# A change to a kernel

A Trainium2 kernel in raw Bass. Each change is traced through the code before it is run; then its result is given, and at the end why.

## The inputs

From the reference program:

~~~python
kernel_name = 'mk_macaron_d2_jaxref_r8_ed6a13'
~~~

The reference program's inputs, by name, type and shape:

~~~text
L0_attn_x: float32 [4, 256, 256]
L0_attn_Wq: float32 [2048, 256]
L0_attn_Wk: float32 [512, 256]
L0_attn_Wv: float32 [512, 256]
L0_attn_Wo: float32 [256, 2048]
L0_ffn_w_gate_up: float32 [2048, 256]
L0_ffn_w_down: float32 [256, 1024]
L1_attn_W_qkv: float32 [768, 256]
L1_attn_W_o: float32 [256, 256]
L1_ffn_gate_w: float32 [8, 256]
L1_ffn_w_gate: float32 [8, 256, 176]
L1_ffn_w_up: float32 [8, 256, 176]
L1_ffn_w_down: float32 [8, 176, 256]
L1_ffn_sw_gate: float32 [256, 704]
L1_ffn_sw_up: float32 [256, 704]
L1_ffn_sw_down: float32 [704, 256]
L1_ffn_shared_gate_w: float32 [256, 1]
~~~

## The kernel

This version passes the check below. Parts that the changes do not touch are left out, as marked.

~~~python
import math
from contextlib import ExitStack
import concourse.bass as bass
from concourse import mybir
P = 128
D = 256
KD = D // P
NB = 4
S = 256
TOK = NB * S
TT = TOK // P
HALF = TOK // 2
TPH = HALF // P
UPH = 2
INTER = 1024
JF = INTER // P
E, I_EXP, I_SH = 8, 176, 704
JM = -(-(E * I_EXP + I_SH) // P)
# ... lines 19 to 25 left out
H1, DH1 = 16, 16
SC1 = DH1 ** -0.5
VC1 = DH1 + 1
NG1 = H1
BLK1 = 3
EPS = 1e-5
SX = 2.0 ** 6
SW = 2.0 ** 10
SH = 2.0 ** 5
SQ = 2.0 ** 4
SP = 2.0 ** 10
SR = 2.0 ** 8
A_N, B_N, C_N, D_N = GLU + D, 4 * D, GLU, D
F32, F16, BF16 = mybir.dt.float32, mybir.dt.float16, mybir.dt.bfloat16
# ... lines 40 to 43 left out
def macaron(nc, x_in, wa_in, wb_in, wc_in, wd_in, wg_in, rope0_in, rope1_in, mask_in, idf_in,
            tri_in, sel_in, out):
    ds = bass.ds
    ctx = ExitStack()
    with ctx:
# ... lines 49 to 52 left out
        WA = sb("WA", [P, A_N * (JF + 1)], F32)
        WB = sb("WB", [P, B_N * (JF + 1)], F32)
# ... lines 55 to 59 left out
        WD16 = WB[:, 0:D_N * 8].bitcast(F16).rearrange("p (c s n) -> p c s n", c=8, s=2)
# ... lines 61 to 63 left out
        XT = sb("XT", [P, 2, KD, TOK], F16)
# ... lines 65 to 69 left out
        T1 = sb("T1", [P, 2, HALF], F32)
        T2 = sb("T2", [P, 2, HALF], F32)
        T3 = sb("T3", [P, HALF], F32)
        NK0 = 2 * KV0 * HALF
        KVR = sb("KVR", [P, NK0 + 2 * TT * KV0 * P], F16)
        KT0 = KVR[:, 0:NK0].rearrange("p (s g t) -> p s g t", s=2, g=KV0)
        V0 = KVR[:, NK0:].rearrange("p (s t n) -> p s t n", s=2, t=TT)
        KZ1 = KVR[:, 0:H1 * HALF].rearrange("p (h t) -> p h t", h=H1)
        QT1 = KVR[:, H1 * HALF:].rearrange("p (h t) -> p h t", t=HALF)
        ARENA = sb("ARENA", [P, 3584], F32)
# ... lines 80 to 84 left out
        QK1 = ARENA[:, 0:2048].bitcast(F16).rearrange("p (a h n) -> p a h n", a=2, h=2 * H1)
# ... lines 86 to 95 left out
        VB1 = WA[:, 0:TT * H1 * VC1].bitcast(F16).rearrange("p (s t h n) -> p s t h n", s=2, t=TT, h=H1)
        O1S = WA[:, 2304:2304 + TT * D].rearrange("p (t n) -> p t n", t=TT)
        ROPE0 = sb("ROPE0", [P, 2, S], F32)
        ROPE1 = sb("ROPE1", [P, 2, 2, DH1], F32)
# ... lines 100 to 108 left out
        PS = ctx.enter_context(nc.psum_tensor("PS", [P, 8, 512], F32))
# ... lines 110 to 123 left out
        turned, turned_hi, turned_lo = sem("turned"), sem("turned_hi"), sem("turned_lo")
# ... lines 125 to 136 left out
        kz_zero, ones_set = sem("kz_zero"), sem("ones_set")
        qk1_in, v1_in, v1_hi, v1_lo = sem("qk1_in"), sem("v1_in"), sem("v1_hi"), sem("v1_lo")
        rope1_mul, rope1_sum, qk1_hi, qk1_lo = (sem(n) for n in ("rope1_mul", "rope1_sum", "qk1_hi", "qk1_lo"))
        qk1_turned, q1_copied, k1_copied = sem("qk1_turned"), sem("q1_copied"), sem("k1_copied")
        scores1, max1_done, shift1_done, shifted1 = (sem(n) for n in ("scores1", "max1_done", "shift1_done", "shifted1"))
        exp1_done, pt1_done, pt1_hi, pt1_lo = (sem(n) for n in ("exp1_done", "pt1_done", "pt1_hi", "pt1_lo"))
        pv1_done, recip1_done, o1_done, proj1_done = (sem(n) for n in ("pv1_done", "recip1_done", "o1_done", "proj1_done"))
        block = ctx.enter_context(nc.Block())
        def after(eng, semaphore, count):
            if not isinstance(count, int) or count > 0:
                eng.wait_ge(semaphore, count)
# ... lines 148 to 154 left out
        ROUTED = [(3, 0), (3, 1), (6, 0), (6, 1)]
        def turn_count(n, u):
            return UPH * TURNS.index((n, u // UPH)) + u % UPH
# ... lines 158 to 161 left out
        def y_ready(eng, phase, u):
# ... lines 163 to 166 left out
            elif phase == 1:
                eng.wait_ge(proj_done, NS0 * hf + NS0 - 1 + u % UPH)
            else:
                eng.wait_ge(proj1_done, u + 1)
# ... lines 171 to 189 left out
        def wait_split(eng, count):
            eng.wait_ge(w_lo, count)
            eng.wait_ge(w_lo_pool, count)
        def splits(f, hf, j):
# ... lines 194 to 199 left out
            if (f, hf) == (1, 1):
                return [split_c(3 * JF + 2 * j, JF + j), split_d(j)]
            if (f, hf) == (2, 0) and isinstance(j, int) and j == 0:
                return [split_c(W_ALL - 1, JM - 1)]
# ... lines 204 to 210 stand in the diff
                side(f, hf, j)
            pairs = (TILES[f] - 1) // 2 - ((f, hf) == (0, 0))
            with eng.Fori((first - 1) // 2, pairs) as pair:
                for e in range(2):
                    step(f, hf, 2 * pair + 1 + e, 1 - e)
            for j in range(2 * pairs + 1, TILES[f]):
                step(f, hf, j, j % 2)
# ... lines 218 to 221 left out
        P0, P1 = H0 // 2, H1 // 4
        N_CONST = 3
        ROUTE_STEPS = 14
        def half_of(q, hf):
# ... lines 226 to 231 stand in the diff
            return 2 * hf + i if i < 2 else 4 + i
        @block.sync
        def _(sp):
            x3 = x_in.rearrange("b (t p) d -> p (b t) d", p=P)
            o3 = out.rearrange("b (t p) d -> p (b t) d", p=P)
            sp.dma_start(X[:, 0:TPH, :], x3[:, 0:TPH, :]).then_inc(dma_x[0], 16)
            sp.dma_start(WA[:, A_N:2 * A_N], wa_in[:, 0:A_N]).then_inc(dma_a[0], 16)
            sp.dma_start(WA[:, 2 * A_N:3 * A_N], wa_in[:, A_N:2 * A_N]).then_inc(dma_a[1], 16)
            sp.dma_start(X[:, TPH:, :], x3[:, TPH:, :]).then_inc(dma_x[1], 16)
# ... lines 241 to 253 left out
        def _(pool):
            pl = nc.gpsimd
            pl.memset(ZERO[:, :], 0.0).then_inc(zeroed, 1)
            pl.memset(NHALF[:, :], -0.5).then_inc(zeroed, 1)
            pl.memset(LNSP[:, :], math.log(SP)).then_inc(zeroed, 1)
            pl.memset(SEL[:, :], 0.0).then_inc(zeroed, 1)
            pl.memset(CMB[:, :, :], 0.0).then_inc(zeroed, 1)
            pl.memset(SWT[:, :], SW).then_inc(zeroed, 1)
            pool.wait_ge(zeroed, 6)
            pl.dma_start(SEL[0:32, :], sel_in).then_inc(dma_sel, 16)
            def turn(n, hf):
                for u in range(UPH * hf, UPH * hf + UPH):
                    c = norm_count(n, u)
                    pool.wait_ge(bn_done, 2 * c + 2)
                    pl.tensor_scalar(RSTD[:, u, 0, :], MV[:, u, :, 1], SX ** -2, EPS * SX ** -2,
                                     ALU.mult, ALU.add).then_inc(var_scaled, 1)
                    pool.wait_ge(var_scaled, c + 1)
                    pl.tensor_tensor(RSTD[:, u, 1, :], RSTD[:, u, 0, :], NHALF[:, :],
                                     ALU.pow).then_inc(rstd_done, 1)
# ... lines 273 to 278 left out
            def glu_step(f, hf, j, a):
                for x in splits(f, hf, j):
                    split(*x)
            def glu_side(f, hf, j):
                if j == 0:
                    turn(*HOSTED[f, hf])
            def rope_sine(r, a):
                pool.wait_ge(rope_swap, 2 * r + 2)
                t2 = T2[:, a, :].rearrange("p (b t) -> p b t", b=2)
                pl.tensor_tensor(t2, t2, ROPE0[:, 1:2, :].broadcast_to([P, 2, S]), ALU.mult).then_inc(rope_sin, 1)
            def rope_add(r, a):
                pool.wait_ge(rope_cos, r + 1)
                pool.wait_ge(rope_sin, r + 1)
                pl.tensor_tensor(T1[:, a, :], T1[:, a, :], T2[:, a, :], ALU.add).then_inc(rope_sum, 1)
            def step0(hf, p, x):
# ... lines 294 to 302 left out
                pl.tensor_tensor(pr, pr, rs.broadcast_to([P, 2, S]), ALU.mult).then_inc(norm_done, 1)
                if x % 2 and more:
                    rope_sine(r + 2 + x // 2, x // 2)
            def attention0(hf, n, th):
                for i in range(KV0 + 2):
                    rope_sine(RU * hf + i, i % 2)
                    rope_add(RU * hf + i, i % 2)
                    if i == (3 if hf else 2):
                        turn(n, th)
                for x in range(4):
                    step0(hf, 0, x)
                with pool.Fori(1, P0 - 1) as p:
                    for x in range(4):
# ... lines 316 to 338 stand in the diff
            run_glu(pool, 0, 0, glu_step, glu_side)
            run_glu(pool, 0, 1, glu_step, glu_side)
            pool.wait_ge(dma_const, 16 * N_CONST)
            attention0(0, 1, 1)
            attention0(1, 2, 0)
            run_glu(pool, 1, 0, glu_step, glu_side)
            run_glu(pool, 1, 1, glu_step, glu_side)
            run_glu(pool, 2, 0, glu_step, lambda f, hf, j: None)
            pool.wait_ge(proj_done, 2 * NS0)
            pool.wait_ge(w_lo_pool, W_ALL)
            k6 = KZ1.rearrange("p (h e) t -> p h e t", e=2)
            pl.memset(k6[P // 2:, :, 0, :], 0.0).then_inc(kz_zero, 1)
            pool.wait_ge(kz_zero, 1)
            pl.memset(k6[0:P // 2, :, 1, :], 0.0).then_inc(kz_zero, 1)
            pool.wait_ge(kz_zero, 2)
            pool.wait_ge(down_done, STEPS[2])
            pl.memset(VB1[:, 0, :, :, DH1:], 1.0).then_inc(ones_set, 1)
            pool.wait_ge(ones_set, 1)
            pl.memset(VB1[:, 1, :, :, DH1:], 0.0).then_inc(ones_set, 1)
# ... lines 358 to 365 stand in the diff
            sc = nc.scalar
            act.dma_start(IDF[:, :], idf_in).then_inc(dma_id, 16)
            act.dma_start(WGR[:, :, :], wg_in).then_inc(dma_wg, 16)
            act.dma_start(T3[:, 0:P], mask_in).then_inc(dma_mask, 16)
            for dst, src in ((ROPE0, rope0_in), (ROPE1, rope1_in), (TRI, tri_in)):
                act.dma_start(dst.ap(), src).then_inc(dma_const, 16)
            def split(c, raw, hi, lo, back):
                after(act, w_lo, c - back + 1)
                after(act, w_lo_pool, c - back + 1)
                sc.activation(hi, raw, ACT.Copy, scale=SW).then_inc(w_hi, 1)
            def turn_high(n, hf):
                for u in range(UPH * hf, UPH * hf + UPH):
                    act.wait_ge(turned, turn_count(n, u) + 1)
                    sc.activation(XT[:, 0, :, u * S:(u + 1) * S],
                                  PS[:, u, :].rearrange("p (k t) -> p k t", k=KD), ACT.Copy).then_inc(turned_hi, 1)
            def routing(n, hf):
                m = ROUTED.index((n, hf))
                act.wait_ge(route, ROUTE_STEPS * m + 2)
                sc.activation(RE[:, 1, :, 0:E], RE[:, 0, :, 0:E], ACT.Exp).then_inc(route_act, 1)
                sc.activation(RE[:, 1, :, E:GATES], RL[:, :, E:GATES], ACT.Tanh, scale=0.5).then_inc(route_act, 1)
            def glu_step(f, hf, j, a):
# ... lines 387 to 391 left out
                sc.activation(T1[:, 0, :], PS[:, GATE[a], :], ACT.Tanh, scale=0.5 / (SX * SW)).then_inc(tanh_done, 1)
# ... lines 393 to 399 left out
                sc.activation(HH[:, a, 0, :], T3[:, :], ACT.Copy).then_inc(hid_hi, 1)
            def glu_side(f, hf, j):
# ... lines 402 to 441 left out
            def attention0(hf, n, th):
                r = RU * hf
                def value_high(i):
                    t = TPH * hf + i
                    act.wait_ge(v_in, t + 1)
                    sc.activation(V0[:, 0, t, :], PS[:, value_bank(hf, i), :], ACT.Copy,
                                  scale=SQ / (SX * SW)).then_inc(v_hi, 1)
# ... lines 449 to 464 left out
                turn_high(n, th)
# ... lines 466 to 468 left out
                    step0(hf, 0, x)
                with act.Fori(1, P0 - 1) as p:
                    for x in range(4):
# ... lines 472 to 488 stand in the diff
                    after(act, pv1_done, g - 3)
                    for i in range(2):
                        act.wait_ge(pt1_done, 2 * g - 3 + i)
                        sc.activation(pt1_part(q % 2, 0, i), PS[:, 6 + i, 0:BLK1 * P], ACT.Copy).then_inc(pt1_hi, 1)
                if lagged(p, q, 0, P1):
                    act.wait_ge(shifted1, g + 1)
                    bank = 4 if q % 2 else 2 * hf
                    sc.activation(PR1[:, q % 2, :].rearrange("p (b n) -> p b n", b=2),
# ... lines 497 to 525 stand in the diff
                step1(hf, P1, 0)
                step1(hf, P1, 1)
                turn_high(5, hf)
            act.wait_ge(dma_a[0], 16)
            split(*split_a(0))
            turn_high(0, 0)
            act.wait_ge(dma_wg, 16)
            sc.activation(WGS[:, 0, :, :], WGR[:, :, :], ACT.Copy, scale=SW).then_inc(wg_hi, 1)
            act.wait_ge(dma_a[1], 16)
            split(*split_a(1))
            run_glu(act, 0, 0, glu_step, glu_side)
            act.wait_ge(dma_b[0], 16)
            run_glu(act, 0, 1, glu_step, glu_side)
# ... lines 539 to 542 left out
                step0(1, P0, x)
            act.wait_ge(dma_c[0], 16)
            run_glu(act, 1, 0, glu_step, glu_side)
            act.wait_ge(dma_c[1], 16)
# ... lines 547 to 553 stand in the diff
            run_glu(act, 3, 1, glu_step, glu_side)
        @block.vector
        def _(dve):
            v = nc.vector
            def split(c, raw, hi, lo, back):
                dve.wait_ge(w_hi, c + 1)
                v.scalar_tensor_tensor(share(lo, 0), share(raw, 0), SW, share(hi, 0), ALU.mult,
                                       ALU.subtract).then_inc(w_lo, 1)
            def add_phase(phase, u):
                y_ready(dve, phase, u)
                v.scalar_tensor_tensor(X[:, 2 * u:2 * u + 2, :], y_tiles(u), Y_SCALE[phase],
                                       X[:, 2 * u:2 * u + 2, :], ALU.mult, ALU.add).then_inc(x_sum, 1)
            def turn_stats(n, hf, units=range(UPH)):
                phase = n - 1 if n < 5 else 4
                for u in (UPH * hf + i for i in units):
                    c = norm_count(n, u)
                    if n:
                        add_phase(phase, u)
                        dve.wait_ge(x_sum, phase * NB + u + 1)
                    else:
                        dve.wait_ge(dma_x[hf], 16)
                    for t in range(2):
                        v.bn_stats(BST[:, u, t, :], X[:, 2 * u + t, :]).then_inc(bn_half, 1)
                    dve.wait_ge(bn_half, 2 * c + 2)
                    for t in range(2):
                        v.bn_aggr(MV[:, u, t, :], BST[:, u, t, :]).then_inc(bn_done, 1)
            def turn_norm(n, hf):
                for u in range(UPH * hf, UPH * hf + UPH):
                    dve.wait_ge(rstd_done, norm_count(n, u) + 1)
                    for t in range(2):
                        v.tensor_scalar(XN[:, u % 2, t, :], X[:, 2 * u + t, :], MV[:, u, t, 0:1],
                                        RSTD[:, u, 1, t:t + 1], ALU.subtract, ALU.mult).then_inc(xn_done, 1)
            def turn_low(n, hf):
                for u in range(UPH * hf, UPH * hf + UPH):
                    dve.wait_ge(turned_hi, turn_count(n, u) + 1)
                    v.tensor_tensor(XT[:, 1, :, u * S:(u + 1) * S], PS[:, u, :].rearrange("p (k t) -> p k t", k=KD),
                                    XT[:, 0, :, u * S:(u + 1) * S], ALU.subtract).then_inc(turned_lo, 1)
# ... lines 591 to 627 left out
            def routing_turned(n, hf):
                dve.wait_ge(cmb_turned, ROUTED.index((n, hf)) + 1)
                v.tensor_copy(CBT[:, hf, :], PS[:, 2 * hf + 1, 0:HALF // 2].bitcast(F16)).then_inc(cbt_done, 1)
            def glu_step(f, hf, j, a):
# ... lines 632 to 634 left out
                v.scalar_tensor_tensor(T2[:, 0, :], T1[:, 0, :], 1.0, PS[:, GATE[a], :], ALU.add,
                                       ALU.mult).then_inc(gated, 1)
# ... lines 637 to 639 left out
                scale = 0.5 * SH / (SX * SW) ** 2 / (1 if f < 2 else SR)
                v.scalar_tensor_tensor(T3[:, :], T2[:, 0, :], scale, PS[:, UP, :], ALU.mult,
                                       ALU.mult).then_inc(up_mul, 1)
                if f >= 2:
                    dve.wait_ge(comb_done, st - STEPS[2] + 1)
                    dve.wait_ge(up_mul, st + 1)
                    v.tensor_tensor(T3[:, :], T3[:, :], PS[:, COMB, :], ALU.mult).then_inc(comb_mul, 1)
# ... lines 647 to 649 left out
                v.tensor_tensor(HH[:, a, 1, :], T3[:, :], HH[:, a, 0, :], ALU.subtract).then_inc(hid_lo, 1)
            def glu_side(f, hf, j):
# ... lines 652 to 654 left out
                        add_phase(5, 0)
                        add_phase(5, 1)
                    return
                if j < 3:
# ... lines 659 to 666 stand in the diff
                dve.wait_ge(rope_swap, 2 * r + 2)
                after(dve, rope_lo, r - 1)
                v.tensor_tensor(T1[:, a, :].rearrange("p (b t) -> p b t", b=2),
                                PS[:, bank, :].rearrange("p (b t) -> p b t", b=2),
                                ROPE0[:, 0:1, :].broadcast_to([P, 2, S]), ALU.mult).then_inc(rope_cos, 1)
            def rope_low(r, a, lo, hi):
                dve.wait_ge(rope_hi, r + 1)
                v.tensor_tensor(lo, T1[:, a, :], hi, ALU.subtract).then_inc(rope_lo, 1)
            def step0(hf, p, x):
                st, r = NS0 * hf + 4 * p + x, RU * hf + KV0 + 2 * p
                more, before = not (isinstance(p, int) and p >= P0 - 1), not (isinstance(p, int) and p in (0, P0))
                if lagged(p, x, 0, P0):
# ... lines 679 to 683 left out
                    v.tensor_scalar(ST[:, x % 2, 1, :], ST[:, x % 2, 0, :], -SC0 / SQ ** 2, None,
                                    ALU.mult).then_inc(shift_done, 1)
# ... lines 686 to 693 left out
                if lagged(p, x, 2, P0):
                    dve.wait_ge(pt_hi, st - 1)
                    bank = odd_bank(hf) + 1 if x % 2 else 6
                    v.scalar_tensor_tensor(PT0[:, x % 2, 1, :], PS[:, bank, :], SP, PT0[:, x % 2, 0, :], ALU.mult,
                                           ALU.subtract).then_inc(pt_lo, 1)
# ... lines 699 to 701 left out
                if lagged(p, x, 3, P0):
                    dve.wait_ge(ot_hi, st - 2)
                    v.scalar_tensor_tensor(OT0[:, 1 - x % 2, 1, :], PS[:, OB, 0:S], 1 / SP, OT0[:, 1 - x % 2, 0, :],
                                           ALU.mult, ALU.subtract).then_inc(ot_lo, 1)
            def attention0(hf, n, th):
                r = RU * hf
                def value_low(i):
                    t = TPH * hf + i
                    dve.wait_ge(v_hi, t + 1)
                    v.scalar_tensor_tensor(V0[:, 1, t, :], PS[:, value_bank(hf, i), :], SQ / (SX * SW),
                                           V0[:, 0, t, :], ALU.mult, ALU.subtract).then_inc(v_lo, 1)
# ... lines 713 to 730 left out
                turn_low(n, th)
                for i in range(2):
                    rope_low(r + KV0 + i, i, QT0[:, i, 1, :], QT0[:, i, 0, :])
                for x in range(4):
                    step0(hf, 0, x)
                with dve.Fori(1, P0 - 1) as p:
                    for x in range(4):
# ... lines 738 to 751 stand in the diff
                if lagged(p, q, 0, P1):
                    dve.wait_ge(scores1, g + 1)
                    bank = 4 if a else 2 * hf
                    for qt, cols in ((0, slice(0, P)), (1, slice(P, 3 * P))):
                        v.tensor_reduce(ST[:, a, qt, :], PS[:, bank:bank + 2, cols], AX.X,
                                        ALU.max).then_inc(max1_done, 1)
                if lagged(p, q, 0, P1):
                    dve.wait_ge(max1_done, 2 * g + 2)
                    v.tensor_scalar(MB1[:, a, :], ST[:, a, 0:2, :].rearrange("p q b -> p (q b)"), -1.0, None,
                                    ALU.mult).then_inc(shift1_done, 1)
                if item := lagged(p, q, 3, P1):
# ... lines 763 to 765 left out
                    dve.wait_ge(pv1_done, g - 2)
                    v.reciprocal(r1, o[:, :, DH1:VC1]).then_inc(recip1_done, 1)
                if lagged(p, q, 2, P1):
                    for i in range(2):
                        dve.wait_ge(pt1_hi, 2 * g - 3 + i)
                        v.tensor_tensor(pt1_part(a, 1, i), PS[:, 6 + i, 0:BLK1 * P], pt1_part(a, 0, i),
                                        ALU.subtract).then_inc(pt1_lo, 1)
                if item:
                    dve.wait_ge(recip1_done, g - 2)
# ... lines 775 to 813 stand in the diff
                for q in range(3):
                    step1(hf, P1, q)
                turn_low(5, hf)
            dve.wait_ge(dma_id, 16)
            v.tensor_copy(IDH[:, :], IDF[:, :]).then_inc(narrowed, 1)
            v.tensor_copy(IDB[:, :], IDF[:, :]).then_inc(narrowed, 1)
            turn_stats(0, 0)
            split(*split_a(0))
            turn_norm(0, 0)
            dve.wait_ge(dma_mask, 16)
            v.tensor_copy(MASK[:, :], T3[:, 0:P]).then_inc(narrowed, 1)
            turn_low(0, 0)
            dve.wait_ge(narrowed, 3)
            dve.wait_ge(wg_hi, 1)
            v.scalar_tensor_tensor(WGS[:, 1, :, :], WGR[:, :, :], SW, WGS[:, 0, :, :], ALU.mult,
                                   ALU.subtract).then_inc(wg_lo, 1)
            split(*split_a(1))
            glu(0, 0)
            glu(0, 1)
            dve.wait_ge(dma_const, 16 * N_CONST)
            attention0(0, 1, 1)
            attention0(1, 2, 0)
            for x in range(3):
                step0(1, P0, x)
# ... lines 838 to 844 stand in the diff
            glu(3, 1)
            for u in range(UPH, NB):
                add_phase(5, u)
        @block.tensor
        def _(pe):
            te = nc.tensor
            def product(dst, left, right, first=True, last=True):
                for n, (a, b) in enumerate(PASSES):
                    ins = te.matmul(dst, left(a), right(b), start=first and n == 0, stop=last and n == 2,
                                    skip_group_check=True)
                return ins
            def turn(n, hf):
                for u in range(UPH * hf, UPH * hf + UPH):
                    if n == 5:
                        pe.wait_ge(o1_done, NG1 * (hf + 1))
                    else:
                        pe.wait_ge(xn_done, 2 * norm_count(n, u) + 2)
                    for t in range(2):
                        for k in range(KD):
                            src = O1S[:, 2 * u + t, k * P:(k + 1) * P] if n == 5 else XN[:, u % 2, t, k * P:(k + 1) * P]
                            ins = te.transpose(PS[:, u, k * S + t * P:k * S + (t + 1) * P], src, IDF[:, :])
                    ins.then_inc(turned, 1)
# ... lines 867 to 869 left out
            def route_logits(n, hf):
                pe.wait_ge(turned_lo, turn_count(n, UPH * hf + 1) + 1)
                if (n, hf) == (3, 0):
                    pe.wait_ge(wg_lo, 1)
                for t in range(TPH):
                    tok = slice((TPH * hf + t) * P, (TPH * hf + t + 1) * P)
# ... lines 876 to 892 left out
            def last_down(f, hf):
                j = TILES[f] - 1
                down(f, hf, j, j % 2, steps_before(f, hf) + j)
            def glu(f, hf, tail):
                w, n = weights(f), GLU_TURN[f]
                tok = slice(hf * HALF, (hf + 1) * HALF)
                def step(f, hf, j, a):
                    st = steps_before(f, hf) + j
                    start = isinstance(j, int) and j == 0
                    if start:
                        pe.wait_ge(turned_lo, turn_count(n, UPH * hf + 1) + 1)
                    if (f, hf) == (0, 0):
                        wait_split(pe, j + 1)
                    if (f, hf) == (2, 0) and isinstance(j, int) and j in (0, 4):
                        wait_split(pe, W_ALL if j else W_ALL - 1)
                    after(pe, gated, st if start else st - 1)
                    for k in range(KD):
                        ins = product(PS[:, GATE[a], :], lambda s: w[:, j, s, k * P:(k + 1) * P],
                                      lambda s: XT[:, s, k, tok], k == 0, k == KD - 1)
                    ins.then_inc(gate_done, 1)
                    if start:
                        tail[0]()
                    after(pe, up_mul, st)
                    for k in range(KD):
                        ins = product(PS[:, UP, :], lambda s: w[:, j, s, D + k * P:D + (k + 1) * P],
                                      lambda s: XT[:, s, k, tok], k == 0, k == KD - 1)
                    ins.then_inc(up_done, 1)
                    if f >= 2:
                        if start:
                            pe.wait_ge(cbt_done, ROUTED.index((n, hf)) + 1)
                        after(pe, comb_mul, st - STEPS[2])
                        te.matmul(PS[:, COMB, :], SEL[:, ds(j * P, P)], CBT[:, hf, :], start=True,
                                  stop=True).then_inc(comb_done, 1)
                    if start:
                        tail[1]()
                        clear(hf)
                    else:
                        down(f, hf, j - 1, 1 - a, st - 1)
                def side(f, hf, j):
                    t = HOSTED[f, hf]
                    if t and j == 2:
# ... lines 934 to 940 stand in the diff
                pe.wait_ge(rope_cos, read)
                for k in range(KD):
                    ins = product(PS[:, bank, :], lambda s: WB16[:, h, s, k * P:(k + 1) * P],
                                  lambda s: XT[:, s, k, hf * HALF:(hf + 1) * HALF], k == 0, k == KD - 1)
# ... lines 945 to 989 left out
            def attention0(hf, n, th):
                r = RU * hf
                tok = slice(hf * HALF, (hf + 1) * HALF)
# ... lines 993 to 999 left out
                pe.wait_ge(turned_lo, turn_count(1, UPH * hf + 1) + 1)
# ... lines 1001 to 1018 left out
                turn(n, th)
                pe.wait_ge(v_lo, TPH * (hf + 1))
                clear(hf)
                pe.wait_ge(turned_lo, turn_count(n, UPH * th + 1) + 1)
                for x in range(4):
                    step0(hf, 0, x)
                with pe.Fori(1, P0 - 1) as p:
                    for x in range(4):
# ... lines 1027 to 1042 stand in the diff
                for i in range(2):
                    for qt, c0 in ((0, 0), (1, P)):
                        te.matmul(PS[:, bank + i, c0:c0 + (qt + 1) * P],
                                  QT1[:, 2 * p + q // 2, i * S + qt * P:i * S + (qt + 1) * P],
                                  KZ1[:, 4 * p + q, i * S:i * S + (qt + 1) * P], start=qt == 0, stop=False,
# ... lines 1048 to 1051 left out
            def step1(hf, p, q):
                g = NG1 * hf + 4 * p + q
# ... lines 1054 to 1063 left out
                if item := lagged(p, q, 3, P1):
# ... lines 1065 to 1074 left out
                    ins.then_inc(pv1_done, 1)
# ... lines 1076 to 1079 left out
                if lagged(p, q, 0, P1):
                    pe.wait_ge(shift1_done, g + 1)
                    for i in range(2):
                        for qt, c0 in ((0, 0), (1, P)):
                            n = (qt + 1) * P
                            ins = te.matmul(PS[:, bank + i, c0:c0 + n], IDB[:, :],
                                            MB1[:, a, 2 * qt + i:2 * qt + i + 1].broadcast_to([P, n]),
# ... lines 1087 to 1124 stand in the diff
                        step1(hf, p, q)
                for q in range(4):
                    step1(hf, P1 - 1, q)
                for q in range(3):
                    step1(hf, P1, q)
                turn(5, hf)
                for u in range(UPH * hf, UPH * hf + UPH):
                    pe.wait_ge(turned_lo, turn_count(5, u) + 1)
                    for t in range(2):
                        for k in range(KD):
                            ins = product(y_tiles(u)[:, t, :], lambda s: XT[:, s, k, (2 * u + t) * P:(2 * u + t + 1) * P],
                                          lambda s: WD16[:, 6 + k, s, :], k == 0, k == KD - 1)
# ... lines 1137 to 1162 left out
def _pack(np, t):
    def feats(w):
        return np.stack([w[:P], w[P:]], axis=1)
    def glu(gate, up, down):
        n = -(-gate.shape[1] // P) * P
        g, u, d = np.zeros((D, n), np.float32), np.zeros((D, n), np.float32), np.zeros((n, D), np.float32)
        g[:, :gate.shape[1]], u[:, :gate.shape[1]], d[:gate.shape[1]] = gate, up, down
        return [np.concatenate([feats(g[:, c:c + P]).reshape(P, D), feats(u[:, c:c + P]).reshape(P, D),
                                d[c:c + P]], axis=1) for c in range(0, n, P)]
# ... lines 1172 to 1179 left out
    side = lambda n, s: np.concatenate([t["L1_ffn_w_" + n].transpose(1, 0, 2).reshape(D, E * I_EXP), t["L1_ffn_sw_" + s]], axis=1)
# ... lines 1181 to 1187 left out
def _tables(np):
    f = np.float32
    scale = f(SQ / (SX * SW))
# ... lines 1191 to 1224 left out
~~~

## The check

Each version is built for the chip and then run in the instruction-level simulator with its race detector on. The run must end, and the outputs must be finite and agree with the reference within bounds. A version can fail by a data race, a semaphore race, a deadlock, NaN or inf, wrong values, a read of memory that it has not written, or a refusal by the build. The simulator fills memory that was never written with NaN and refuses most reads of bytes that still belong to an earlier tile.

## Change 1, to the kernel above

~~~diff
--- before.py
+++ after.py
@@ -204,7 +204,20 @@
             return []
         HOSTED = {(0, 0): (0, 1), (0, 1): (1, 0), (1, 0): (2, 1), (1, 1): (3, 0), (2, 0): (3, 1),
                   (2, 1): (4, 0), (3, 0): (6, 1), (3, 1): None}
-        def run_glu(eng, f, hf, step, side):
+        def run_glu(eng, f, hf, step, side, tile=None):
+            if (f, hf) == (2, 1):
+                for j in range(3):
+                    step(f, hf, j, j % 2)
+                    side(f, hf, j)
+                with eng.Fori(0, TPH // 2) as b:
+                    for e in range(2):
+                        for x in range(3):
+                            tile(2 * b + e, e, x)
+                            step(f, hf, 3 + 6 * b + 3 * e + x, (1 + e + x) % 2)
+                        tile(2 * b + e, e, 3)
+                for j in range(3 + 3 * TPH, JM):
+                    step(f, hf, j, j % 2)
+                return
             first = 5 if HOSTED[f, hf] in ROUTED else 3
             for j in range(first):
                 step(f, hf, j, j % 2)
@@ -226,6 +239,14 @@
             return slice(hf * HALF, (hf + 1) * HALF)
         def odd_bank(hf):
             return 2 * (1 - hf)
+        def qk_bank(hf, i):
+            return 2 + i % 2 if hf else 0
+        def v_bank(hf, i):
+            return 4 + i % 2 if hf else 1
+        def turned_bank(hf):
+            return 6 if hf else 0
+        def place(hf, i):
+            return i % 2 if hf else 1
         def pt1_part(a, s, i):
             return PT1[:, a, s, i * BLK1 * P:(i + 1) * BLK1 * P]
         def value_bank(hf, i):
@@ -316,23 +337,17 @@
                         step0(hf, p, x)
                 for x in range(4):
                     step0(hf, P0 - 1, x)
-            def attention1(hf, n, th):
-                for i in range(TPH):
-                    t, a = TPH * hf + i, i % 2
-                    pool.wait_ge(rope1_mul, 3 * t + 3)
-                    after(pool, qk1_hi, 2 * t)
-                    after(pool, qk1_lo, 2 * t)
-                    pl.tensor_tensor(T3[:, :], T1[:, a, :], T2[:, a, :], ALU.add).then_inc(rope1_sum, 1)
-                    t4 = T3[:, :].rearrange("p (h o n) -> p h o n", o=1, n=DH1)
-                    pool.wait_ge(qk1_hi, 2 * t + 2)
-                    q4 = QK1[:, a, 0:H1, :].rearrange("p h (c s n) -> p h c s n", c=2, s=2)
-                    k4 = QK1[:, a, H1:, :].rearrange("p h (s c n) -> p h s c n", c=2, s=2)
-                    pl.tensor_tensor(q4[:, :, :, 1, :], t4[:, 0:H1].broadcast_to([P, H1, 2, DH1]),
-                                     q4[:, :, :, 0, :], ALU.subtract).then_inc(qk1_lo, 1)
-                    pl.tensor_tensor(k4[:, :, 1, :, :], t4[:, H1:].broadcast_to([P, H1, 2, DH1]),
-                                     k4[:, :, 0, :, :], ALU.subtract).then_inc(qk1_lo, 1)
-                    if i == 1:
-                        turn(n, th)
+            def tile1(hf, t, a):
+                pool.wait_ge(rope1_mul, 3 * t + 3)
+                pl.tensor_tensor(T1[:, a, :], T1[:, a, :], T2[:, a, :], ALU.add).then_inc(rope1_sum, 1)
+                t4 = T1[:, a, :].rearrange("p (h o n) -> p h o n", o=1, n=DH1)
+                pool.wait_ge(qk1_hi, 2 * t + 2)
+                q4 = QK1[:, a, 0:H1, :].rearrange("p h (c s n) -> p h c s n", c=2, s=2)
+                k4 = QK1[:, a, H1:, :].rearrange("p h (s c n) -> p h s c n", c=2, s=2)
+                pl.tensor_tensor(q4[:, :, :, 1, :], t4[:, 0:H1].broadcast_to([P, H1, 2, DH1]),
+                                 q4[:, :, :, 0, :], ALU.subtract).then_inc(qk1_lo, 1)
+                pl.tensor_tensor(k4[:, :, 1, :, :], t4[:, H1:].broadcast_to([P, H1, 2, DH1]),
+                                 k4[:, :, 0, :, :], ALU.subtract).then_inc(qk1_lo, 1)
             turn(0, 0)
             split(*split_a(0))
             split(*split_a(1))
@@ -358,8 +373,13 @@
             pool.wait_ge(ones_set, 2)
             turn(3, 1)
             turn(4, 0)
-            attention1(0, 4, 1)
-            attention1(1, 6, 0)
+            with pool.Fori(0, TPH) as t:
+                tile1(0, t, place(0, 0))
+            turn(4, 1)
+            for i in range(TPH):
+                tile1(1, TPH + i, place(1, i))
+                if i == 1:
+                    turn(6, 0)
             turn(6, 1)
         @block.scalar
         def _(act):
@@ -472,17 +492,34 @@
                         step0(hf, p, x)
                 for x in range(4):
                     step0(hf, P0 - 1, x)
-            def copies1(hf, i):
-                t = TPH * hf + i
+            def values1_high(hf, i, t):
+                act.wait_ge(v1_in, t + 1)
+                sc.activation(VB1[:, 0, t, :, 0:DH1], PS[:, v_bank(hf, i), 0:D].rearrange("p (h n) -> p h n", n=DH1),
+                              ACT.Copy, scale=SQ / (SX * SW)).then_inc(v1_hi, 1)
+            def qk1_high(hf, t, a):
+                act.wait_ge(rope1_sum, t + 1)
+                t4 = T1[:, a, :].rearrange("p (h o n) -> p h o n", o=1, n=DH1)
+                q4 = QK1[:, a, 0:H1, :].rearrange("p h (c s n) -> p h c s n", c=2, s=2)
+                k4 = QK1[:, a, H1:, :].rearrange("p h (s c n) -> p h s c n", c=2, s=2)
+                sc.activation(q4[:, :, :, 0, :], t4[:, 0:H1].broadcast_to([P, H1, 2, DH1]),
+                              ACT.Copy).then_inc(qk1_hi, 1)
+                sc.activation(k4[:, :, 0, :, :], t4[:, H1:].broadcast_to([P, H1, 2, DH1]),
+                              ACT.Copy).then_inc(qk1_hi, 1)
+            def copies1(hf, i, t):
                 act.wait_ge(qk1_turned, t + 1)
-                q = PS[:, 6, :].bitcast(F16).rearrange("p (h t) -> p h t", t=P)
-                k = PS[P // 2:, 7, :].bitcast(F16).rearrange("p (h t) -> p h t", t=P)
-                after(act, pv1_done, NG1 * hf)
-                sc.activation(QT1[:, :, i * P:(i + 1) * P], q, ACT.Copy).then_inc(q1_copied, 1)
-                act.wait_ge(kz_zero, 2)
+                q = PS[:, turned_bank(hf), :].bitcast(F16).rearrange("p (h t) -> p h t", t=P)
+                k = PS[P // 2:, turned_bank(hf) + 1, :].bitcast(F16).rearrange("p (h t) -> p h t", t=P)
+                sc.activation(QT1[:, :, ds(i * P, P)], q, ACT.Copy).then_inc(q1_copied, 1)
                 act.wait_ge(k1_copied, t + 1)
-                sc.activation(KZ1.rearrange("p (h e) t -> p h e t", e=2)[P // 2:, :, 1, i * P:(i + 1) * P], k,
+                sc.activation(KZ1.rearrange("p (h e) t -> p h e t", e=2)[P // 2:, :, 1, ds(i * P, P)], k,
                               ACT.Copy).then_inc(q1_copied, 1)
+            def tile1(t, e, x):
+                if x == 0:
+                    values1_high(0, e, t)
+                if x == 1:
+                    qk1_high(0, t, place(0, e))
+                if x == 2:
+                    copies1(0, t, t)
             def step1(hf, p, q):
                 g = NG1 * hf + 4 * p + q
                 if lagged(p, q, 2, P1):
@@ -497,29 +534,24 @@
                                   PS[:, bank:bank + 2, 0:384], ACT.Exp, bias=LNSP[:, :],
                                   scale=SC1 / SQ ** 2).then_inc(exp1_done, 1)
             def attention1(hf, n, th):
-                for i in range(TPH):
-                    t, a = TPH * hf + i, i % 2
-                    act.wait_ge(v1_in, t + 1)
-                    sc.activation(VB1[:, 0, t, :, 0:DH1], PS[:, 4 + a, 0:D].rearrange("p (h n) -> p h n", n=DH1),
-                                  ACT.Copy, scale=SQ / (SX * SW)).then_inc(v1_hi, 1)
-                    act.wait_ge(rope1_sum, t + 1)
-                    if i >= 2:
-                        act.wait_ge(qk1_turned, t - 1)
-                    t4 = T3[:, :].rearrange("p (h o n) -> p h o n", o=1, n=DH1)
-                    q4 = QK1[:, a, 0:H1, :].rearrange("p h (c s n) -> p h c s n", c=2, s=2)
-                    k4 = QK1[:, a, H1:, :].rearrange("p h (s c n) -> p h s c n", c=2, s=2)
-                    sc.activation(q4[:, :, :, 0, :], t4[:, 0:H1].broadcast_to([P, H1, 2, DH1]),
-                                  ACT.Copy).then_inc(qk1_hi, 1)
-                    sc.activation(k4[:, :, 0, :, :], t4[:, H1:].broadcast_to([P, H1, 2, DH1]),
-                                  ACT.Copy).then_inc(qk1_hi, 1)
-                    if i:
-                        copies1(hf, i - 1)
-                copies1(hf, TPH - 1)
-                turn_high(n, th)
-                if (n, th) in ROUTED:
+                if hf:
+                    for i in range(TPH):
+                        t = TPH + i
+                        values1_high(hf, i, t)
+                        if i >= 2:
+                            act.wait_ge(qk1_turned, t - 1)
+                        qk1_high(hf, t, place(hf, i))
+                        if i == 1:
+                            act.wait_ge(pv1_done, NG1)
+                        if i:
+                            copies1(hf, i - 1, t - 1)
+                    copies1(hf, TPH - 1, TT - 1)
+                    turn_high(n, th)
                     routing(n, th)
                 for q in range(4):
                     step1(hf, 0, q)
+                    if q == 2 and hf == 0:
+                        turn_high(n, th)
                 with act.Fori(1, P1) as p:
                     for q in range(4):
                         step1(hf, p, q)
@@ -547,7 +579,8 @@
             act.wait_ge(dma_d, 16)
             run_glu(act, 1, 1, glu_step, glu_side)
             run_glu(act, 2, 0, glu_step, glu_side)
-            run_glu(act, 2, 1, glu_step, glu_side)
+            act.wait_ge(kz_zero, 2)
+            run_glu(act, 2, 1, glu_step, glu_side, tile1)
             attention1(0, 4, 1)
             attention1(1, 6, 0)
             run_glu(act, 3, 0, glu_step, glu_side)
@@ -659,8 +692,8 @@
                     (turn_stats, turn_norm, turn_low)[j](*t)
                 if t in ROUTED and j >= 3:
                     (routing_ranks, routing_weights)[j - 3](*t)
-            def glu(f, hf):
-                run_glu(dve, f, hf, glu_step, glu_side)
+            def glu(f, hf, tile=None):
+                run_glu(dve, f, hf, glu_step, glu_side, tile)
                 if HOSTED[f, hf] in ROUTED:
                     routing_turned(*HOSTED[f, hf])
             def rope_cosine(r, bank, a):
@@ -738,14 +771,34 @@
                         step0(hf, p, x)
                 for x in range(4):
                     step0(hf, P0 - 1, x)
-            def copies1(hf, i):
-                t = TPH * hf + i
+            def rotate1(hf, i, t):
+                a = place(hf, i)
+                dve.wait_ge(qk1_in, t + 1)
+                ps = PS[:, qk_bank(hf, i), :]
+                p2, t2 = (x.rearrange("p (h n e) -> p h n e", n=DH1 // 2, e=2) for x in (ps, T2[:, a, :]))
+                sn = ROPE1[:, i % 2:i % 2 + 1, 1, :].rearrange("p o (n e) -> p o n e", e=2)
+                v.tensor_tensor(T1[:, a, :].rearrange("p (h n) -> p h n", n=DH1), ps.rearrange("p (h n) -> p h n", n=DH1),
+                                ROPE1[:, i % 2:i % 2 + 1, 0, :].broadcast_to([P, 2 * H1, DH1]),
+                                ALU.mult).then_inc(rope1_mul, 1)
+                for e in range(2):
+                    v.tensor_tensor(t2[:, :, :, e], p2[:, :, :, 1 - e],
+                                    sn[:, :, :, e].broadcast_to([P, 2 * H1, DH1 // 2]),
+                                    ALU.mult).then_inc(rope1_mul, 1)
+                dve.wait_ge(v1_hi, t + 1)
+                v.scalar_tensor_tensor(VB1[:, 1, t, :, 0:DH1],
+                                       PS[:, v_bank(hf, i), 0:D].rearrange("p (h n) -> p h n", n=DH1),
+                                       SQ / (SX * SW), VB1[:, 0, t, :, 0:DH1], ALU.mult,
+                                       ALU.subtract).then_inc(v1_lo, 1)
+            def copies1(hf, i, t):
                 dve.wait_ge(qk1_turned, t + 1)
-                dve.wait_ge(kz_zero, 2)
-                after(dve, pv1_done, NG1 * hf)
-                k = PS[0:P // 2, 7, :].bitcast(F16).rearrange("p (h t) -> p h t", t=P)
-                v.tensor_copy(KZ1.rearrange("p (h e) t -> p h e t", e=2)[0:P // 2, :, 0, i * P:(i + 1) * P],
+                k = PS[0:P // 2, turned_bank(hf) + 1, :].bitcast(F16).rearrange("p (h t) -> p h t", t=P)
+                v.tensor_copy(KZ1.rearrange("p (h e) t -> p h e t", e=2)[0:P // 2, :, 0, ds(i * P, P)],
                               k).then_inc(k1_copied, 1)
+            def tile1(t, e, x):
+                if x == 0:
+                    rotate1(0, e, t)
+                if x == 2:
+                    copies1(0, t, t)
             def step1(hf, p, q):
                 g = NG1 * hf + 4 * p + q
                 a = q % 2
@@ -775,39 +828,28 @@
                     v.tensor_tensor(O1S[:, TPH * hf:TPH * hf + 4, ds((4 * item[0] + item[1]) * DH1, DH1)],
                                     o[:, :, 0:DH1], r1.broadcast_to([P, 4, DH1]), ALU.mult).then_inc(o1_done, 1)
             def attention1(hf, n, th):
-                for i in range(TPH):
-                    t, a = TPH * hf + i, i % 2
-                    dve.wait_ge(qk1_in, t + 1)
-                    after(dve, rope1_sum, t - 1)
-                    ps = PS[:, 2 * hf + a, :]
-                    p2, t2 = (x.rearrange("p (h n e) -> p h n e", n=DH1 // 2, e=2) for x in (ps, T2[:, a, :]))
-                    sn = ROPE1[:, a:a + 1, 1, :].rearrange("p o (n e) -> p o n e", e=2)
-                    v.tensor_tensor(T1[:, a, :].rearrange("p (h n) -> p h n", n=DH1),
-                                    ps.rearrange("p (h n) -> p h n", n=DH1),
-                                    ROPE1[:, a:a + 1, 0, :].broadcast_to([P, 2 * H1, DH1]),
-                                    ALU.mult).then_inc(rope1_mul, 1)
-                    for e in range(2):
-                        v.tensor_tensor(t2[:, :, :, e], p2[:, :, :, 1 - e],
-                                        sn[:, :, :, e].broadcast_to([P, 2 * H1, DH1 // 2]),
-                                        ALU.mult).then_inc(rope1_mul, 1)
-                    dve.wait_ge(v1_hi, t + 1)
-                    v.scalar_tensor_tensor(VB1[:, 1, t, :, 0:DH1], PS[:, 4 + a, 0:D].rearrange("p (h n) -> p h n", n=DH1),
-                                           SQ / (SX * SW), VB1[:, 0, t, :, 0:DH1], ALU.mult,
-                                           ALU.subtract).then_inc(v1_lo, 1)
-                    if i:
-                        copies1(hf, i - 1)
-                    if i == 0:
-                        turn_stats(n, th)
-                    if i == 2:
-                        turn_norm(n, th)
-                copies1(hf, TPH - 1)
-                turn_low(n, th)
-                if (n, th) in ROUTED:
+                if hf:
+                    for i in range(TPH):
+                        t = TPH + i
+                        dve.wait_ge(qk1_lo, 2 * t - 2)
+                        rotate1(hf, i, t)
+                        if i == 1:
+                            dve.wait_ge(pv1_done, NG1)
+                        if i:
+                            copies1(hf, i - 1, t - 1)
+                        if i == 0:
+                            turn_stats(n, th)
+                        if i == 2:
+                            turn_norm(n, th)
+                    copies1(hf, TPH - 1, TT - 1)
+                    turn_low(n, th)
                     routing_ranks(n, th)
                     routing_weights(n, th)
                     routing_turned(n, th)
                 for q in range(4):
                     step1(hf, 0, q)
+                    if hf == 0 and q < 3:
+                        (turn_stats, turn_norm, turn_low)[q](n, th)
                 with dve.Fori(1, P1) as p:
                     for q in range(4):
                         step1(hf, p, q)
@@ -838,7 +880,8 @@
             glu(1, 0)
             glu(1, 1)
             glu(2, 0)
-            glu(2, 1)
+            dve.wait_ge(kz_zero, 2)
+            glu(2, 1, tile1)
             attention1(0, 4, 1)
             attention1(1, 6, 0)
             glu(3, 0)
@@ -934,7 +977,7 @@
                         turn(*t)
                     if t in ROUTED and j == 3:
                         route_logits(*t)
-                run_glu(pe, f, hf, step, side)
+                run_glu(pe, f, hf, step, side, tile1)
                 if HOSTED[f, hf] in ROUTED:
                     route_turn(*HOSTED[f, hf])
             def queries(hf, h, bank, r, read):
@@ -1027,16 +1070,35 @@
                         step0(hf, p, x)
                 for x in range(4):
                     step0(hf, P0 - 1, x)
-            def turn_qk(hf, i):
-                t, a = TPH * hf + i, i % 2
+            def project1(hf, i, t):
+                for k in range(KD):
+                    ins = product(PS[:, qk_bank(hf, i), :].rearrange("p (c n) -> p c n", c=2),
+                                  lambda s: XT[:, s, k, ds(t * P, P)], lambda s: WD16[:, 3 * k:3 * k + 2, s, :],
+                                  k == 0, k == KD - 1)
+                ins.then_inc(qk1_in, 1)
+                if hf and i >= 2:
+                    pe.wait_ge(v1_lo, t - 1)
+                for k in range(KD):
+                    ins = product(PS[:, v_bank(hf, i), 0:D], lambda s: XT[:, s, k, ds(t * P, P)],
+                                  lambda s: WD16[:, 3 * k + 2, s, :], k == 0, k == KD - 1)
+                ins.then_inc(v1_in, 1)
+            def turn_qk(hf, t, a):
                 pe.wait_ge(qk1_lo, 2 * t + 2)
-                after(pe, q1_copied, 2 * t)
                 for x in range(H1):
                     src = QK1[:, a, :, :].rearrange("p h n -> p (h n)")[:, x * P:(x + 1) * P]
-                    dst = PS[:, 6 if x < H1 // 2 else 7, :].bitcast(F16)
+                    dst = PS[:, turned_bank(hf) + x // (H1 // 2), :].bitcast(F16)
                     y = x % (H1 // 2)
                     ins = te.transpose(dst[:, y * P:(y + 1) * P], src, IDH[:, :])
                 ins.then_inc(qk1_turned, 1)
+            def tile1(t, e, x):
+                if x == 0:
+                    pe.wait_ge(turned_lo, turn_count(4, 1) + 1)
+                    project1(0, e, t)
+                if x == 2:
+                    pe.wait_ge(v1_lo, t + 1)
+                    turn_qk(0, t, place(0, e))
+                if x == 3:
+                    pe.wait_ge(q1_copied, 2 * t + 2)
             def scores_of(hf, p, q):
                 bank = 4 if q % 2 else 2 * hf
                 after(pe, exp1_done, NG1 * hf + 4 * p + q - 1)
@@ -1087,38 +1149,31 @@
                                             start=False, stop=qt == 1, skip_group_check=True)
                     ins.then_inc(shifted1, 1)
             def attention1(hf, n, th):
-                pe.wait_ge(turned_lo, turn_count(4, UPH * hf + 1) + 1)
-                for i in range(TPH):
-                    t, a = TPH * hf + i, i % 2
-                    tok = slice(t * P, (t + 1) * P)
-                    if i >= 2:
-                        pe.wait_ge(rope1_mul, 3 * t - 3)
-                    for k in range(KD):
-                        ins = product(PS[:, 2 * hf + a, :].rearrange("p (c n) -> p c n", c=2),
-                                      lambda s: XT[:, s, k, tok], lambda s: WD16[:, 3 * k:3 * k + 2, s, :],
-                                      k == 0, k == KD - 1)
-                    ins.then_inc(qk1_in, 1)
-                    if (hf, i) == (0, 0):
-                        last_down(2, 1)
-                    if i >= 2:
-                        pe.wait_ge(v1_lo, t - 1)
-                    for k in range(KD):
-                        ins = product(PS[:, 4 + a, 0:D], lambda s: XT[:, s, k, tok],
-                                      lambda s: WD16[:, 3 * k + 2, s, :], k == 0, k == KD - 1)
-                    ins.then_inc(v1_in, 1)
-                    if i:
-                        turn_qk(hf, i - 1)
-                turn_qk(hf, TPH - 1)
-                turn(n, th)
-                pe.wait_ge(turned_lo, turn_count(n, UPH * th + 1) + 1)
-                if (n, th) in ROUTED:
+                if hf:
+                    pe.wait_ge(turned_lo, turn_count(4, UPH + 1) + 1)
+                    for i in range(TPH):
+                        t = TPH + i
+                        if i >= 2:
+                            pe.wait_ge(rope1_mul, 3 * t - 3)
+                        project1(hf, i, t)
+                        if i:
+                            after(pe, q1_copied, 2 * t - 2)
+                            turn_qk(hf, t - 1, place(hf, i - 1))
+                    pe.wait_ge(q1_copied, 2 * TT - 2)
+                    turn_qk(hf, TT - 1, place(hf, TPH - 1))
+                    turn(n, th)
                     route_logits(n, th)
                     route_turn(n, th)
                     pe.wait_ge(cbt_done, ROUTED.index((n, th)) + 1)
+                else:
+                    last_down(2, 1)
                 pe.wait_ge(ones_set, 2)
                 pe.wait_ge(q1_copied, 2 * TPH * (hf + 1))
                 scores_of(hf, 0, 0)
                 for q in range(4):
+                    if q == 3 and hf == 0:
+                        turn(n, th)
+                        pe.wait_ge(turned_lo, turn_count(n, UPH * th + 1) + 1)
                     step1(hf, 0, q)
                 with pe.Fori(1, P1 - 1) as p:
                     for q in range(4):
~~~

### Trace

1. The diff, hunk by hunk.
- `run_glu` gains `tile`. GLU (2,1) becomes 3 unrolled steps, then `Fori(0, TPH // 2)` with six steps and two tiles per trip, then `range(3 + 3 * TPH, JM)`.
- Helpers: `qk_bank` (0 for half 0), `v_bank` (1), `turned_bank` (0 and 1), `place` (1).
- Pool: `tile1` sums in place in T1 instead of T3, and runs in `Fori(0, TPH)` before `turn(4, 1)`.
- Scalar: `values1_high`, `qk1_high`, `copies1`, `tile1`. `turn_high(4,1)` moves after `step1` q=2, and `kz_zero` is waited once.
- Vector: `rotate1`, `copies1`, `tile1`. The stats, norm and low stages of (4,1) follow q=0, 1, 2.
- Tensor: `project1`, `turn_qk`, `tile1`. `last_down(2, 1)` opens attention1(0), and `turn(4,1)` comes before q=3.

2. Step cover. JM = ceil((8*176+704)/128) = ceil(16.5) = 17. Unrolled j = 0..2. With b=0, e=0, x=0..2, j = 3,4,5; e=1 gives 6,7,8; b=1 gives 9..14; the tail is `range(15, 17)`. Parity is `(1 + e + x) % 2`: j=3 gives 1, j=6 gives 0, j=14 (e=1, x=2) gives 0. All match j%2, and `last_down` uses j=16, a=0. Tiles are t = 2b+e = 0..3. ROPE1 is picked by `i % 2` with i=e, which is t%2. The cover is exact.

3. Are banks 0 and 1 free in the loop? Half 1's turn and y units are u=2,3, so GLU (2,1) accumulates in banks 2 and 3, as `turn` with `PS[:, u, :]` suggests. Hosted `turn(4,0)` uses banks 0 and 1 and ends with `turn_low` at side j=2. `pe.wait_ge(turned_lo, turn_count(4, 1) + 1)` precedes `project1`. A `start` flag clears only its own bank's bits, so the y sums in other banks survive (the Trainium skill's PSUM page). GATE, UP and COMB have hidden definitions; four remaining banks fit them.

4. Bank reuse within tile t. `project1` writes bank 0 (512 columns) and bank 1. Vector reads bank 0 after `qk1_in`, scalar reads bank 1 after `v1_in`, and vector reads bank 1 after `v1_hi`. Could `turn_qk` overwrite them early? It waits `v1_lo >= t+1` and `qk1_lo >= 2t+2`; the latter follows `rope1_sum`, which follows `rope1_mul >= 3t+3`. Both reads are over. Next tile: x=3 waits `q1_copied >= 2t+2` (t=0: 2; t=3: 8). Scalar's second copy follows `k1_copied >= t+1`, so vector's bank 1 read is also over. No collision remains.

5. SBUF scratch, one slot a=1. GLU uses T1[:,0], T2[:,0] and T3; the tile uses T1[:,1] and T2[:,1], and T3 is no longer shared. Does `rotate1` of t+1 overwrite T1[:,1] while Pool or scalar reads it? Vector first passed `qk1_turned >= t+1`, which needs `qk1_lo` 2t+2, which needs `qk1_hi` 2t+2. All readers are done. QK1 slot 1: scalar rewrites it only after its own `qk1_turned` wait in `copies1`. Pool reads back its in-place T1 after `qk1_hi`, itself after `rope1_sum`, so the same-engine read after write has a semaphore. QK1 slot 1 is ARENA words 1024..2047; HH's address is left out, so its separation cannot be shown here.

6. Half 1 slots alternate. Vector waits `qk1_lo >= 2t-2`: t=4 needs 6; t=5 (slot 1) needs 8, which is all of tile 3; t=6 (slot 0) needs 10, which is tile 4; t=7 needs 12, tile 5. The same wait covers T2. QK1 rewrites at i>=2 wait `qk1_turned >= t-1`: t=6 needs 5, tile 4's turn. At t=5, slot 1's last turn is tile 3, already observed by scalar. This closes.

7. KZ1, QT1 and VB1 are now written during GLU (2,1). Could QT1's part of KVR still hold V0? GLU (3,x) follows attention1 and no split follows (2,0), so weights in VB1's part of WA would already be ruined by the old placement. Attention0 tensors were finished before kz's `proj_done >= 2 * NS0`. Zeroing is met by `wait_ge(kz_zero, 2)` on both writers ahead of the GLU. Pool reaches those memsets without anything from GLU (2,1), so that wait cannot lock. VB1's ones and zeros precede Pool's `turn(4, 0)`, whose rstd feeds the turn that gates `project1`; values therefore follow them. WD16 is covered by `wait_split(pe, W_ALL)` at (2,0) j=4.

8. Deadlock in the loop. For t=0: PE projects, then issues j=3 and j=4. Scalar passes `v1_in`, j=3, then waits `rope1_sum`, which needs vector's x=0 and Pool only. Vector's `v1_hi` wait is met before scalar's j=3. PE's x=2 needs scalar's x=1, which comes before scalar's j=4. Scalar and vector at x=2 need `qk1_turned`, after PE's j=4, whose down of j=3 needs only finished work. PE's j=5 needs hidden work of j=4, already done before x=2. PE's x=3 needs the two copies, which lie before the others' j=5. No cycle, and b=1 repeats it with counts shifted. Pool's loop waits `rope1_mul` 3, 6, 9, 12 and `qk1_hi` 2, 4, 6, 8.

9. Deadlock around `turn(4,1)`. Vector: q0, stats, q1, norm, q2, low. Pool reaches `turn(4,1)` once tile 3 is done. PE after q2 waits `xn_done`, after vector's q1. Scalar's `turn_high` follows its q2, which needs PE's q2 shift and vector's q2 shift; neither needs the turn. Vector's q2 needs `pt1_hi` 1 and 2, issued by scalar in q2 before its exp. `turned_lo` then frees PE's q3. It closes.

10. Banks in the first attention steps. Scores use 0,1 and 4,5, with transposes read from 6 and 7. Banks 2 and 3 hold y until `add_phase`, then the turn; the lag-3 value product first runs at q=3, after the `turned_lo` wait. Score writes to banks 0 and 1 wait `q1_copied >= 8`. `last_down` before scores lies behind the final hidden values, so GATE and UP readers are finished. Its down also precedes `turn_high`'s new XT half 1.
   XN is written at vector's q=1 beside live PR1/PT1; their addresses are left out, so no overlap is shown.

11. Half 1 PE waits. `turn_qk(t-1)` waits `q1_copied >= 2t-2`: t=5 needs 8, t=7 needs 12; the last needs 14, tiles 0..6. `pv1_done >= 16` stands on both copiers at i=1, ahead of the first overwrite of KZ1 and QT1. Turn order (4,1), (5,0), (6,0) is unchanged, so `turn_count` and `norm_count` hold.

12. Build legality. Dynamic `ds(i * P, P)` slices step only within free dimensions. Outputs to PSUM are matmuls or transposes, and Pool touches only SBUF. Transposes write eight 128-wide fp16 blocks per bank, 2 KiB exactly. PE's `tile1` is bound before `glu` is called.

13. Weighing. No printed line shows a fault. The riskiest new access is the next tile's `project1` writing banks 0 and 1 over the transposed q and k; `pe.wait_ge(q1_copied, 2 * t + 2)` closes it. A remaining doubt is the hidden addresses (HH against QK1 slot 1, XN against PR1/PT1). The forecast is a pass.

Verdict before the run: it passes the check (chance of passing: 82 in 100).

### Result

The version passed the check.

## Why change 1 passed

A near version produced NaN or inf:

~~~text
NonfiniteError: XT has 10605 nonfinite elements, 16.18194580078125%
~~~

From that version to this one:

~~~diff
--- before.py
+++ after.py
@@ -1093,4 +1093,5 @@
             def tile1(t, e, x):
                 if x == 0:
+                    pe.wait_ge(turned_lo, turn_count(4, 1) + 1)
                     project1(0, e, t)
                 if x == 2:
~~~

The riskiest place is the start of tile 0. `qk_bank` and `v_bank` put half 0's projections in banks 0 and 1, where the hosted `turn(4, 0)` has just left its transposes in `PS[:, u, :]`. On PE, the old attention1 opened with a `turned_lo` wait. The new `tile1` carries it as `pe.wait_ge(turned_lo, turn_count(4, 1) + 1)`. Vector's `turn_low` handles u=0, then u=1, each after `turned_hi`, so this count means both banks have been read and both parts of XT are written before `project1`.

The near version lacked only that line. PE could go from the transposes, which its `side` issues after step j=2, straight into `project1(0, e, t)`. The message counts 10605 elements as 16.18194580078125 per cent, which fits a checked view of 65536 = 128 * 2 * 256 elements. That is the size of one unit's high part of XT, which `turn_high` writes and `turn_low` reads; a GLU matmul's read `XT[:, s, k, tok]`, 128 * 512, has the same size, so the count alone does not tell them apart.

Likely `project1` had replaced unit 0's transposes in bank 0 with projections still scaled by SX * SW = 2^16, and the F16 copy overflowed for raw magnitudes above about 1. The message names neither the unit nor the writing instruction. The rule is in the code: a bank may be refilled only after its last reader, and PE's products may read XT only after both parts are written.

The trace in hindsight. The forecast was right. Step 3 decided it: it asked whether banks 0 and 1 are free and closed on `pe.wait_ge(turned_lo, turn_count(4, 1) + 1)`, the one line the near version lacks. Step 13 ranked the `q1_copied` wait as the riskiest instead; no run shows what removing that would do (not run). Steps 3 (GATE, UP, COMB banks), 5 (HH beside QK1 slot 1) and 10 (XN beside PR1 and PT1) rested on left-out lines. The pass settles these for the simulated check; it settles nothing about the chip.

To carry over. When work moves from a later phase into a loop that shares PSUM banks with a hosted stage, check that the wait which opened the old phase moves too, and that its count covers the last reader of every bank the new code writes and the last writer of what it reads.
